# Linear attention, top-2 expert MLP, residual sum and closing layer normalisation

A Trainium2 kernel in raw Bass, and a series of changes to it. Each change is traced through the code, then its result is given.

The kernel takes 2048 tokens in 16 chunks of 128 through linear attention and normalisation, routes each token to two of eight experts, and scatters its rows into expert regions of `zbuf`. A loop over tiles then loads 128 rows at a time into `zin`, runs the expert MLP on the tensor, scalar and vector engines, and places the results by token in `both`. At the end each pair of chunks adds its two expert rows and `zall`, either on the tensor engine in `sum_ps` or on gpsimd and the vector engine in `s1` and `s2`. `bn_stats`, `bn_aggr` and a power of -0.5 give the scale `frs` and shift `fshift`, and the scalar engine, with the vector engine for one chunk, writes `res`, which the sync queue stores. Each engine has its own program, and explicit semaphore counts order them.

## The inputs

The reference program's inputs, by name, type and shape:

~~~text
L0_attn_x: float32 [1, 2048, 128]
L0_attn_Wq: float32 [128, 128]
L0_attn_Wk: float32 [128, 128]
L0_attn_Wv: float32 [128, 128]
L0_attn_Wo: float32 [128, 128]
L0_ffn_router_scale: float32 [128]
L0_ffn_router_w: float32 [128, 8]
L0_ffn_gating_w: float32 [8, 2, 256, 128]
L0_ffn_linear_w: float32 [8, 256, 128]
L0_ffn_per_expert_scale: float32 [8]
~~~

## The kernel

This version passes the check below. Parts that the changes do not touch are left out, as marked.

~~~python
from contextlib import ExitStack
import concourse.bass as bass
from concourse import mybir
from concourse.alu_op_type import AluOpType as ALU
F32 = mybir.dt.float32
F32R = mybir.dt.float32r
I32 = mybir.dt.int32
U32 = mybir.dt.uint32
ACT = mybir.ActivationFunctionType
AX = mybir.AxisListType
P = 128
D = 128
T = 2048
CHUNKS = T // P
GROUP = 4
GROUPS = CHUNKS // GROUP
PAIR = 2
PAIRS = CHUNKS // PAIR
PE_PAIRS = (2, 4, 6)
POOL_PAIRS = (1, 3, 5, 7)
V_CHUNK = CHUNKS - 2
BATCHES = ((0, 1), (1, 3), (3, 5), (5, 7), (7, 8))
H, HD = 16, 8
HE = HD + 1
KV = H * HE * HD
HEADS = [(0, 6), (6, 12), (12, 16)]
E, K, HID = 8, 2, 256
HB = HID // P
REGION = T + P
SPARE = E * REGION
BUFS = 8
FULL = T * K // P
TILES = FULL + E - 1
ROUNDS, REST = divmod(TILES, BUFS)
NSPARE = TILES - FULL
PADS = E + NSPARE
ROW = D + 2
LN_EPS, RMS_EPS, DEN_MIN = 1e-5, 1e-6, 1e-6
BELOW = -3.0e38
CONST = {}
_at = 0
for _name, _n in (("tri", P), ("stri", P), ("ident", P), ("ones", P), ("block", H * HE), ("desc", GROUP * E),
                  ("tok", K * GROUP), ("ebase", E), ("tile", TILES), ("half", GROUP), ("pad", PADS)):
    CONST[_name] = (_at, _at + _n)
    _at += _n
NCONST = _at
class Steps:
    def __init__(self, eng, sem):
        self.eng, self.sem, self.base, self.n = eng, sem, 0, 0
    def start(self, base):
        self.base, self.n = base, 0
    def ready(self, last=0):
        self.eng.wait_ge(self.sem, self.base + self.n - last)
    def did(self, ins):
        ins.then_inc(self.sem, 1)
        self.n += 1
    def chain(self, ins):
        self.did(ins)
        self.ready()
def build(nc, xT, x, wqkv, wo, rw, rscale, pes, gate_w, lin_w, consts, out):
    zbuf = nc.dram_tensor("zbuf", (SPARE + NSPARE * P, ROW), F32, kind="Internal").ap()
    both = nc.dram_tensor("both", (K * T + PADS * P, D), F32, kind="Internal").ap()
    with ExitStack() as ctx:
        def sb(name, shape, dt=F32):
            return ctx.enter_context(nc.sbuf_tensor(name, shape, dt))
        def bank(name, shape):
            return ctx.enter_context(nc.psum_tensor(name, shape, F32))
        def sem(name):
            return ctx.enter_context(nc.semaphore(name))
        C = sb("C", [P, NCONST])
        def const(name):
            a, b = CONST[name]
            return C[:, a:b]
# ... lines 74 to 119 left out
        R = {n: sb("r_" + n, [P, GROUP, E]) for n in names}
# ... lines 121 to 164 left out
        B = [bank(f"bank{i}", [P, 512]) for i in range(8)]
# ... lines 166 to 263 left out
        def is_last(g):
            return isinstance(g, int) and g == GROUPS - 1
        def has_own(g):
            return isinstance(g, int) and g == GROUPS - 2
        def rows_of(g):
            return rows2 if has_own(g) else rows
        def slot_of(g):
            return slot2 if has_own(g) else slot
        def wait_for_rows(eng, g):
            if not has_own(g):
                eng.wait_ge(scattered, 16 * (K * GROUP * (g - 1 if is_last(g) else g) + 1))
        def total_of(g):
            c = slice(PAIR * g, PAIR * g + PAIR)
            return sum_ps[g].rearrange("p (c d) -> p c d", d=D) if g in PE_PAIRS else s2[:, c, :]
        def exists(g, m):
            return not isinstance(g, int) or 0 <= GROUP * g + m < CHUNKS
        def groups(eng, step, start=lambda g: None):
            for m in range(-2, 2):
                step(0, m, None)
# ... lines 283 to 291 left out
        def at(k):
            return slice(k, k + 1) if isinstance(k, int) else bass.ds(k, 1)
        def after(eng, signal, count):
            if not (isinstance(count, int) and count <= 0):
                eng.wait_ge(signal, count)
        def tiles(eng, *stages):
            def step(k, n, rounds=0):
                for lag, stage in stages:
                    if not isinstance(k, int) or 0 <= k - lag < TILES:
                        stage(k - lag, (n - lag) % BUFS, rounds + (n - lag) // BUFS)
            for k in range(REST):
                step(k, k)
            with eng.Fori(0, ROUNDS) as i:
                for b in range(BUFS):
                    step(BUFS * i + (REST + b), REST + b, i)
            for k in range(TILES, TILES + max(lag for lag, _ in stages)):
                step(k, k)
        block = ctx.enter_context(nc.Block())
        @block.sync
        def _(sp):
# ... lines 312 to 320 left out
            def save_z(g):
                if is_last(g):
                    sp.wait_ge(z_done, GROUP * g + GROUP // 2)
                    sp.wait_ge(v_z_done, GROUP // 2)
                else:
                    sp.wait_ge(z_done, GROUP * g + GROUP)
                sp.dma_start(zall[:, bass.ds(GROUP * g, GROUP), :], zs[:, :, :]).then_inc(z_saved, 16)
            def load(g):
                for j in range(GROUP):
                    n = GROUP * g + j
                    sp.wait_ge(qkv_done, n - GROUP + 1)
                    sp.dma_start(xTs[:, j, :], xT[:, bass.ds(n * P, P)]).then_inc(xT_loaded[j], 16)
                if not isinstance(g, int):
                    save_z(g - 2)
# ... lines 335 to 345 left out
            sp.wait_ge(pads_done, 1)
            end = sp.alloc_register("rows_end")
            for e in range(E):
                sp.reg_load(end, cnt_i[0:1, e:e + 1])
                at = sp.snap(end, min_val=0, max_val=SPARE - P)
                sp.dma_start(zbuf[bass.ds(at, P), :], pads[:, e, :]).then_inc(padded, 16)
            sp.dma_start(zbuf[SPARE:, :].rearrange("(b p) r -> p b r", p=P), pads[:, E:, :]).then_inc(padded, 16)
# ... lines 353 to 358 left out
            sp.wait_ge(padded, 16 * (E + 1))
            sp.wait_ge(scattered, 16 * (K * (CHUNKS - GROUP) + 1))
            sp.wait_ge(scattered2, 16 * K * GROUP)
            for b in range(BUFS):
# ... lines 363 to 366 left out
                    sp.reg_load(row, tile_r[0:1, bass.ds(k, 1)])
                    at = sp.snap(row, min_val=0, max_val=SPARE + (NSPARE - 1) * P)
                    sp.wait_ge(placed[b], 16 * i)
                    sp.dma_start(zin[:, b, :], zbuf[bass.ds(at, P), :]).then_inc(zin_loaded[b], 16)
            for k in range(BUFS * ROUNDS, TILES):
                b = k % BUFS
                sp.reg_load(row, tile_r[0:1, k:k + 1])
                at_row = sp.snap(row, min_val=0, max_val=SPARE + (NSPARE - 1) * P)
                sp.wait_ge(placed[b], 16 * ROUNDS)
                sp.dma_start(zin[:, b, :], zbuf[bass.ds(at_row, P), :]).then_inc(zin_loaded[b], 16)
            for b in range(BUFS):
                sp.wait_ge(placed[b], 16 * (ROUNDS + (b < REST)))
            for g in range(PAIRS):
                a = K * g * PAIR * P
                sp.dma_start(pl[:, g * PAIR:(g + 1) * PAIR, :, :].rearrange("p c k d -> p c (k d)"),
                             both[a:a + K * PAIR * P, :].rearrange("(c p k) d -> p c (k d)", p=P, k=K))\
                  .then_inc(pl_loaded[g], 16)
            for g in range(PAIRS):
                sp.wait_ge(res_done, PAIR * (g + 1) - (g == PAIRS - 1))
                if g == PAIRS - 1:
                    sp.wait_ge(res_v_done, 1)
                sp.dma_start(out[g * PAIR * P:(g + 1) * PAIR * P, :].rearrange("(c p) d -> p c d", p=P),
                             res[:, g * PAIR:(g + 1) * PAIR, :]).then_inc(stored, 16)
            sp.wait_ge(stored, 16 * PAIRS)
        @block.gpsimd
        def _(pool):
            pool.dma_start(w_r0[:, :], rw).then_inc(scattered, 16)
            pool.memset(v1[:, :, :], 1.0).then_inc(pool_set_up, 1)
            pool.memset(pads[:, :, :], 0.0).then_inc(pool_set_up, 1)
            pool.wait_ge(c_loaded, 16)
            pool.wait_ge(pool_set_up, 2)
            pool.tensor_copy(pads[:, :, D + 1].bitcast(I32), const("pad"))\
                .then_inc(pads_done, 1)
            def outer(g, m):
                n, s = GROUP * g + m, m % GROUP
                pool.wait_ge(phi_done, n + 1)
                after(pool, pre_done, 3 * (n - GROUP + 1))
                a = v1[:, s, :].rearrange("p (h e) -> p h e", e=HE).unsqueeze(3).to_broadcast([P, H, HE, HD])
                b = qk[:, s, D:2 * D].rearrange("p (h d) -> p h d", d=HD).unsqueeze(2).to_broadcast([P, H, HE, HD])
                pool.tensor_tensor(kv[:, s, :].rearrange("p (h e d) -> p h e d", e=HE, d=HD), a, b,
                                   ALU.mult).then_inc(kv_done, 1)
            def norm_pow(g):
                pool.wait_ge(vare_done, g + 1)
                pool.tensor_tensor(rstd[:, :], vare[:, :], const("half"), ALU.pow).then_inc(rstd_done, 1)
            def rms_pow(g):
                pool.wait_ge(zsqe_done, g + 1)
                pool.tensor_tensor(rrms[:, :], zsqe[:, :], const("half"), ALU.pow).then_inc(rrms_done, 1)
            def scatter(g, part=range(GROUP), of_rank=range(K)):
                pool.wait_ge(route_done, g + 1)
                for j in part:
                    pool.wait_ge(rows_done, GROUP * g + j + 1)
                    for r in of_rank:
                        c = r * GROUP + j
                        pool.indirect_dma_start(
                            zbuf, bass.IndirectOffsetOnAxis(ap=slot_of(g)[:, c:c + 1].bitcast(U32), axis=0),
                            rows_of(g)[:, j, r, :], None)\
                            .then_inc(scattered2 if has_own(g) else scattered, 16)
            def step(g, m, route):
                if route == 0:
# ... lines 426 to 436 left out
            for m in range(-2, 2):
                step(0, m, None)
            for g in range(GROUPS):
                for m in range(2, 6):
                    step(g, m, m - 2 if g else None)
            last = GROUPS - 1
            norm_pow(last)
            scatter(last - 1, (0,), (0,))
            rms_pow(last)
            scatter(last - 1, (0,), (1,))
            scatter(last - 1, (1, 2, 3))
            scatter(last)
            def place(k, b):
                pool.wait_ge(yout_done, k + 1)
                pool.sem_inc(scatter_go, 1)
                pool.indirect_dma_start(
                    both, bass.IndirectOffsetOnAxis(ap=zin[:, b, D + 1:D + 2].bitcast(U32), axis=0),
                    yout[:, b, :], None).then_inc(placed[b], 16)
            with pool.Fori(0, ROUNDS) as i:
                for b in range(BUFS):
                    place(BUFS * i + b, b)
            for k in range(BUFS * ROUNDS, TILES):
                place(k, k % BUFS)
            def power(n):
                a, b = (PAIR * g for g in BATCHES[n])
                pool.wait_ge(fvar_done, n + 1)
                pool.tensor_tensor(frs[:, a:b], fvar[:, a:b], const("half")[:, 0:b - a], ALU.pow)\
                    .then_inc(frs_done, 1)
            def add(g):
                c = slice(PAIR * g, PAIR * g + PAIR)
                pool.wait_ge(pl_loaded[g], 16)
                pool.tensor_tensor(s1[:, c, :], pl[:, c, 0, :], pl[:, c, 1, :], ALU.add).then_inc(s1_done, 1)
            add(1)
            add(3)
            power(0)
            add(5)
            power(1)
            add(7)
            power(2)
            power(3)
            power(4)
        @block.tensor
        def _(pe):
            def project(g, m):
                n = GROUP * g + m
                pe.wait_ge(xT_loaded[m % GROUP], 16 * (g + m // GROUP + 1))
                after(pe, act_in, 3 * n)
                pe.matmul(qkv_ps[:, 0:3 * D], xTs[:, m % GROUP, :], w_qkv[:, :], start=True, stop=True)\
                  .then_inc(qkv_done, 1)
            def prefix(g, m):
                n, s = GROUP * g + m, m % GROUP
                pe.wait_ge(phi_done, n + 1)
                after(pe, oT_done, n - 1)
                pe.transpose(qT_ps, qk[:, s, 0:D], const("ident")).then_inc(qTp_done, 1)
                pe.wait_ge(kv_done, n + 1)
                for b, (h0, h1) in enumerate(HEADS):
                    after(pe, pre_used, 3 * (n - 1) + b + 1 if not isinstance(g, int) or n else 0)
                    c0, c1 = h0 * HE * HD, h1 * HE * HD
                    pe.matmul(pre_ps[b][:, 0:c1 - c0], const("tri"), kv[:, s, c0:c1], start=True, stop=True)\
                      .then_inc(pre_done, 1)
            def state(g, m):
                n, s = GROUP * g + m, m % GROUP
                pe.wait_ge(state_used, n + 1)
                pe.matmul(state_ps, qk[:, s, D:2 * D], v1[:, s, :], start=False, stop=False,
                          skip_group_check=True).then_inc(state_done, 1)
                pe.wait_ge(qT_done, n + 1)
                after(pe, inter_used, n)
                pe.matmul(inter_ps, qT[:, m % 2, :], state_m[:, m % 2, :], start=True, stop=True)\
                  .then_inc(inter_done, 1)
            def turn_o(g, m):
                n = GROUP * g + m
                pe.wait_ge(o_done, n + 1)
                pe.wait_ge(qT_done, n + 2 if exists(g, m + 1) else CHUNKS)
                pe.transpose(oT_ps, o[:, m % 2, :], const("ident")).then_inc(oTp_done, 1)
            def put_out(g, m):
                n = GROUP * g + m
                after(pe, y_used, n)
                pe.matmul(y_ps, const("ident"), xs[:, at(n), :].rearrange("p c d -> p (c d)"),
                          start=True, stop=False)
                pe.wait_ge(oT_done, n + 1)
                pe.matmul(y_ps, oT[:, m % 2, :], w_o[:, :], start=False, stop=True).then_inc(y_done, 1)
            def turn_z(g):
                pe.wait_ge(z_done, GROUP * g + GROUP)
                for i in range(GROUP):
                    t = pe.transpose(turn_ps[:, i * P:(i + 1) * P], zs[:, i, :], const("ident"))
                t.then_inc(zTp_done, 1)
            def logits(g):
                pe.wait_ge(zT_done, g + 1)
                for i in range(GROUP):
                    t = pe.matmul(lg_ps[:, E * i:E * i + E], zT[:, i, :], w_r[:, :], start=True, stop=True)
                t.then_inc(lg_done, 1)
            def turn_last_z():
                pe.wait_ge(z_done, CHUNKS - GROUP // 2)
                for i in range(GROUP // 2):
                    t = pe.transpose(turn_ps[:, i * P:(i + 1) * P], zs[:, i, :], const("ident"))
                t.then_inc(zTp_done, 1)
                pe.wait_ge(v_z_done, GROUP // 2)
                pe.wait_ge(act_in, 3 * CHUNKS)
                for i in range(GROUP // 2, GROUP):
                    t = pe.transpose(qkv_ps[:, i * P:(i + 1) * P], zs[:, i, :], const("ident"))
                t.then_inc(zTp_done, 1)
            def last_logits():
                for i in range(GROUP):
                    if i % (GROUP // 2) == 0:
                        pe.wait_ge(zT_done, GROUPS + i // (GROUP // 2))
                    t = pe.matmul(lg_ps[:, E * i:E * i + E], zT[:, i, :], w_r[:, :], start=True, stop=True)
                t.then_inc(lg_done, 1)
            def ranks(g):
                pe.wait_ge(ind_done, g + 1)
                flat = R["ind"][:, :, :].rearrange("p c e -> p (c e)")
                n = GROUP * E
                pe.matmul(rank_ps[:, 0:n], const("stri"), flat, start=True, stop=True).then_inc(rank_done, 1)
                pe.matmul(rank_ps[:, n:2 * n], const("ones"), flat, start=True, stop=True).then_inc(rank_done, 1)
            def clear_state():
                pe.wait_ge(c_loaded, 16)
                pe.wait_ge(set_up, 1)
                pe.matmul(state_ps, zero[:, 0:P], zero[:, :], start=True, stop=False, skip_group_check=True)\
                  .then_inc(state_zero, 1)
            pe.wait_ge(w_loaded, 16)
            def step(g, m, route):
                if route == 2:
                    if exists(g, m - 1):
                        prefix(g, m - 1)
                    if exists(g, m + 2):
                        project(g, m + 2)
                    pe.wait_ge(qT_done, GROUP * g + m if exists(g, m - 1) else CHUNKS)
                    turn_z(g - 1)
                    if exists(g, m - 1):
                        state(g, m - 1)
                    pe.wait_ge(y_used, GROUP * g + m - 2 if exists(g, m - 3) else CHUNKS)
                    logits(g - 1)
                    if exists(g, m - 2):
# ... lines 569 to 603 left out
            def look_up(k, b):
                pe.reg_load(expert[b % 4], tile_e[0:1, at(k)])
            def expert_of(b):
                return pe.snap(expert[b % 4], min_val=0, max_val=E - 1)
            def turn_in(k, b, rnd):
                pe.wait_ge(zin_loaded[b], 16 * (rnd + 1))
                pe.transpose(zinT_ps[b % 2][:, 0:P], zin[:, b, 0:D], const("ident")).then_inc(zinTp_done, 1)
            def gates(k, b, rnd):
                e = expert_of(b)
                hi, lo = w_hi[:, bass.ds(e, 1), :], w_lo[:, bass.ds(e, 1), :]
                hi, lo = (w.rearrange("p e h -> p (e h)") for w in (hi, lo))
                pe.wait_ge(zin_lo_done, k + 1)
                g = gate_ps[b % 2][:, :]
                pe.matmul(g, zin_hi[:, b % 2, :], hi, start=True, stop=False)
                pe.matmul(g, zin_hi[:, b % 2, :], lo, start=False, stop=False)
                pe.matmul(g, zin_lo[:, b % 2, :], hi, start=False, stop=True).then_inc(gate_done, 1)
                if not isinstance(k, int) or k + 1 < TILES:
                    look_up(k + 1, b + 1)
            def output(k, b, rnd):
                e = expert_of(b)
                pe.wait_ge(actT_done, k + 1)
                for h in range(HB):
                    mm = pe.matmul(yout_ps[b % 2][:, 0:D], actT[:, b % 2, h, :],
                                   w_l[:, bass.ds(e * (HB * D) + h * D, D)], start=(h == 0), stop=(h == HB - 1))
                mm.then_inc(yp_done, 1)
            def turn_act(k, b, rnd):
                pe.wait_ge(act_done, k + 1)
                for h in range(HB):
                    mm = pe.transpose(actT_ps[b % 2][:, h * P:(h + 1) * P], act[:, b % 2, h * P:(h + 1) * P],
                                      const("ident"))
                mm.then_inc(actTp_done, 1)
# ... lines 635 to 641 left out
            pe.wait_ge(yout_done, TILES)
            for g in PE_PAIRS:
                c = slice(PAIR * g, PAIR * g + PAIR)
                pe.matmul(sum_ps[g], const("ident"), zall[:, c, :].rearrange("p c d -> p (c d)"),
                          start=True, stop=False)
            for g in PE_PAIRS:
                c = slice(PAIR * g, PAIR * g + PAIR)
                pe.wait_ge(pl_loaded[g], 16)
                pe.matmul(sum_ps[g], const("ident"), pl[:, c, 0, :], start=False, stop=False)
                pe.matmul(sum_ps[g], const("ident"), pl[:, c, 1, :], start=False, stop=True).then_inc(sum_done, 1)
        @block.scalar
        def _(ac):
            def inputs(g, m):
                n = GROUP * g + m
                ac.wait_ge(qkv_done, n + 1)
                after(ac, phi_done, n - 1)
                ac.activation(eqk[:, m % 2, :], qkv_ps[:, 0:2 * D], ACT.Exp).then_inc(act_in, 1)
                ac.activation(rqk[:, m % 2, :], qkv_ps[:, 0:2 * D], ACT.Relu).then_inc(act_in, 1)
                after(ac, state_done, n - GROUP + 1)
                after(ac, kv_done, n - GROUP + 1)
                ac.activation(v1[:, m % GROUP, :].rearrange("p (h e) -> p h e", e=HE)[:, :, 0:HD],
                              qkv_ps[:, 2 * D:3 * D].rearrange("p (h d) -> p h d", d=HD),
                              ACT.Copy).then_inc(act_in, 1)
            def copy_qT(g, m):
                n = GROUP * g + m
                ac.wait_ge(qTp_done, n + 1)
                after(ac, inter_done, n - 1)
                ac.copy(qT[:, m % 2, :], qT_ps).then_inc(qT_done, 1)
            def copy_oT(g, m):
                n = GROUP * g + m
                ac.wait_ge(oTp_done, n + 1)
                after(ac, y_done, n - 1)
                ac.copy(oT[:, m % 2, :], oT_ps).then_inc(oT_done, 1)
            def copy_y(g, m, aside):
                n, s = GROUP * g + m, m % GROUP
                ac.wait_ge(y_done, n + 1)
                after(ac, negm_done, g + m // GROUP)
                ac.activation(y[:, GROUP if aside else s, :], y_ps, ACT.Identity, accum_out=ysum[:, s:s + 1]).then_inc(y_used, 1)
            def spread(g, chunks=range(GROUP)):
                ac.wait_ge(negm_done, g + 2 if is_last(g) and GROUP - 1 in chunks else g + 1)
                after(ac, y_moved, g)
                for i in chunks:
                    after(ac, ssq_done, GROUP * g + i)
                    ac.activation(junk[:, 0, :], y[:, i, :], ACT.Square, bias=negm[:, i:i + 1],
                                  accum_out=ssq[:, i:i + 1]).then_inc(ssq_done, 1)
            def normalise(g, chunks=range(GROUP)):
                ac.wait_ge(shift_done, g + 1)
                ac.wait_ge(rstd_done, g + 1)
                after(ac, rows_done, GROUP * g)
                ac.wait_ge(z_saved, 16 * (g + 1))
                for i in chunks:
                    ac.activation(zs[:, i, :], y[:, i, :], ACT.Identity, bias=shift[:, i:i + 1],
                                  scale=rstd[:, i:i + 1]).then_inc(z_done, 1)
            def move_y(g):
                ac.wait_ge(z_done, GROUP * g + GROUP)
                ac.wait_ge(y_used, GROUP * g + GROUP + 1)
                ac.copy(y[:, 0, :], y[:, GROUP, :]).then_inc(y_moved, 1)
            def squares(g, chunks=range(GROUP)):
                for i in chunks:
                    ac.wait_ge(z_done, GROUP * g + i + 1)
                    after(ac, zsq_done, GROUP * g + i)
                    ac.activation(junk[:, 1, :], zs[:, i, :], ACT.Square,
                                  accum_out=zsq[:, i:i + 1]).then_inc(zsq_done, 1)
            def copy_zT(g):
                ac.wait_ge(zTp_done, g + 1)
                ac.copy(zT[:, :, :].rearrange("p c t -> p (c t)"), turn_ps[:, :]).then_inc(zT_done, 1)
            def copy_last_zT():
                for half, turned in enumerate((turn_ps, qkv_ps)):
                    chunks = slice(half * GROUP // 2, (half + 1) * GROUP // 2)
                    ac.wait_ge(zTp_done, GROUPS + half)
                    ac.copy(zT[:, chunks, :].rearrange("p c t -> p (c t)"),
                            turned[:, chunks.start * P:chunks.stop * P]).then_inc(zT_done, 1)
            def copy_logits(g):
                ac.wait_ge(lg_done, g + 1)
                ac.copy(lgs[:, :, :].rearrange("p c e -> p (c e)"), lg_ps).then_inc(lgs_done, 1)
            def fill_rows(g):
                if is_last(g):
                    ac.wait_ge(v_z_done, GROUP // 2)
                wait_for_rows(ac, g)
                for i in range(GROUP):
                    ac.activation(rows_of(g)[:, i, :, 0:D], zs[:, i, :].unsqueeze(1).to_broadcast([P, K, D]),
                                  ACT.Copy).then_inc(rows_done, 1)
            def exp_logits(g):
                ac.wait_ge(dlog_done, g + 1)
                ac.activation(R["elog"][:, :, :], R["dlog"][:, :, :], ACT.Exp).then_inc(elog_done, 1)
            def split_weights(i):
                ac.wait_ge(wg_loaded[i], 16)
                for e in range(i * E // GROUP, (i + 1) * E // GROUP):
                    ac.copy(w_hi[:, e, :], w_g[:, e, :]).then_inc(w_hi_done, 1)
            ac.preload_act_table_set("exp_and_others")
            ac.wait_ge(pool_set_up, 1)
            def step(g, m, route):
# ... lines 734 to 772 left out
                if route == 3:
                    if is_last(g):
                        spread(g, (3,))
                    else:
                        fill_rows(g - 1)
                if isinstance(g, int) and g == 0 and m >= 2:
# ... lines 779 to 782 left out
            normalise(last, ahead)
            squares(last, ahead)
            copy_last_zT()
            copy_logits(last)
            exp_logits(last)
            ac.preload_act_table_set("gelu_apprx_tanh_and_others")
            fill_rows(last)
            def split_zin(k, b, rnd):
                ac.wait_ge(zinTp_done, k + 1)
                ac.copy(zin_hi[:, b % 2, :], zinT_ps[b % 2][:, 0:P]).then_inc(zin_hi_done, 1)
            def gelu_gate(k, b, rnd):
                ac.wait_ge(gate_done, k + 1)
                ac.activation(gelu[:, b % 2, :], gate_ps[b % 2][:, 0:HID], ACT.Gelu_apprx_tanh).then_inc(gelu_done, 1)
            def copy_actT(k, b, rnd):
                ac.wait_ge(actTp_done, k + 1)
                ac.copy(actT[:, b % 2, :, :].rearrange("p h t -> p (h t)"), actT_ps[b % 2][:, 0:HID])\
                  .then_inc(actT_done, 1)
            tiles(ac, (0, split_zin), (1, gelu_gate), (2, copy_actT))
            for n, (first, end) in enumerate(BATCHES):
                ac.wait_ge(fshift_done, n + 1)
                ac.wait_ge(frs_done, n + 1)
                for g in range(first, end):
                    for j in range(PAIR):
                        i = PAIR * g + j
                        if i != V_CHUNK:
                            ac.activation(res[:, i, :], total_of(g)[:, j, :], ACT.Identity, bias=fshift[:, i:i + 1],
                                          scale=frs[:, i:i + 1]).then_inc(res_done, 1)
        @block.vector
        def _(ve):
            st = Steps(ve, dve_steps)
            ve.memset(zero[:, :], 0.0).then_inc(set_up, 1)
            ve.wait_ge(c_loaded, 16)
            ve.tensor_copy(tok[:, :], const("tok")).then_inc(set_up, 1)
            ve.wait_ge(wr_loaded, 32)
            ve.wait_ge(scattered, 16)
            ve.wait_ge(z_saved, 16)
            ve.tensor_scalar(w_r[:, :], w_r0[:, :], w_rs[:, 0:1], None, ALU.mult).then_inc(set_up, 1)
            st.chain(ve.tensor_copy(base[:, 0, :], const("ebase")))
            lead = st.n
            def heads(t, n=H):
                return t.rearrange("p (h e) -> p h e", e=HE)
            def features(g, m):
                n, s = GROUP * g + m, m % GROUP
                ve.wait_ge(act_in, 3 * (n + 1))
                after(ve, state_done, n - GROUP + 1)
                after(ve, kv_done, n - GROUP + 1)
                ve.scalar_tensor_tensor(out=qk[:, s, :], in0=eqk[:, m % 2, :], scalar=1.0, in1=rqk[:, m % 2, :],
                                        op0=ALU.min, op1=ALU.add).then_inc(phi_done, 1)
            def mask_state(g, m):
                n = GROUP * g + m
                if isinstance(g, int) and n < 1:
                    ve.wait_ge(state_zero, 1)
                else:
                    ve.wait_ge(state_done, n)
                after(ve, inter_done, n - 1)
                ve.tensor_tensor(state_m[:, m % 2, :], state_ps, const("block"), ALU.mult).then_inc(state_used, 1)
            def attend(g, m, between):
                n, s = GROUP * g + m, m % GROUP
                q = qk[:, s, 0:D].rearrange("p (h d) -> p h d", d=HD)
                for b, (h0, h1) in enumerate(HEADS):
                    ve.wait_ge(pre_done, 3 * n + b + 1)
                    if b == 0:
# ... lines 845 to 847 left out
                    ve.tensor_tensor(
                        prod[:, h0 * HE * HD:h1 * HE * HD].rearrange("p (h e d) -> p h e d", e=HE, d=HD),
                        pre_ps[b][:, 0:cols].rearrange("p (h e d) -> p h e d", e=HE, d=HD),
                        q[:, h0:h1, :].unsqueeze(2).to_broadcast([P, nh, HE, HD]), ALU.mult).then_inc(pre_used, 1)
                    between(b)
                ve.wait_ge(pre_used, 3 * (n + 1))
# ... lines 854 to 867 left out
                ve.wait_ge(inter_used, n + 1)
                ve.tensor_scalar(den[:, :], heads(num2[:, :])[:, :, HD], DEN_MIN, None, ALU.max).then_inc(den_done, 1)
                between(6)
                ve.wait_ge(den_done, n + 1)
# ... lines 872 to 875 left out
                ve.tensor_tensor(o[:, m % 2, :].rearrange("p (h d) -> p h d", d=HD), heads(num2[:, :])[:, :, 0:HD],
                                 rden[:, :].unsqueeze(2).to_broadcast([P, H, HD]), ALU.mult).then_inc(o_done, 1)
                between(8)
            def by_token(t):
                return t.unsqueeze(2).to_broadcast([P, GROUP, E])
            def by_rank(t):
                return t.unsqueeze(1).to_broadcast([P, K, GROUP, E])
            def tt(out, a, b, op, last=0):
                st.ready(last)
                st.did(ve.tensor_tensor(out, a, b, op))
            def ts(out, a, s1, s2, op0, op1=None, last=0):
                st.ready(last)
                st.did(ve.tensor_scalar(out, a, s1, s2, op0) if op1 is None else
                       ve.tensor_scalar(out, a, s1, s2, op0, op1))
            def reduce(out, a, op, last=0):
                st.ready(last)
                st.did(ve.tensor_reduce(out, a, AX.X, op))
            def inverse(out, a, last=0):
                st.ready(last)
                st.did(ve.reciprocal(out, a))
            def copy(out, a, last=0):
                st.ready(last)
                st.did(ve.tensor_copy(out, a))
            desc = const("desc").rearrange("p (c e) -> p c e", e=E)
            A = {n: t[:, :, :] for n, t in R.items()} | {n: t[:, :] for n, t in R1.items()}
            rank_of, tot_of = rank[:, 0], rank[:, 1]
            def mean(g, a, b):
                ve.wait_ge(y_used, GROUP * g + b)
                ve.tensor_scalar(negm[:, a:b], ysum[:, a:b], -1.0 / D, None, ALU.mult).then_inc(negm_done, 1)
            def mean_and_variance(g, i):
                if i == 1:
                    mean(g, 0, GROUP)
                if i == 4:
                    ve.wait_ge(ssq_done, GROUP * g + GROUP)
                    ve.tensor_scalar(vare[:, :], ssq[:, :], 1.0 / D, LN_EPS, ALU.mult, ALU.add)\
                      .then_inc(vare_done, 1)
                if i == 8:
                    ve.wait_ge(rstd_done, g + 1)
                    ve.wait_ge(negm_done, g + 2 if is_last(g) else g + 1)
                    ve.tensor_tensor(shift[:, :], negm[:, :], rstd[:, :], ALU.mult).then_inc(shift_done, 1)
            def choose(g, i):
                if i == 1:
# ... lines 918 to 920 left out
                    else:
                        ve.wait_ge(zsq_done, GROUP * g + GROUP)
                    ve.tensor_scalar(zsqe[:, :], zsq[:, :], D * RMS_EPS, None, ALU.add).then_inc(zsqe_done, 1)
                if i == 3:
                    ve.wait_ge(lgs_done, g + 1)
# ... lines 926 to 993 left out
            def normalise_behind():
                ve.wait_ge(shift_done, GROUPS)
                ve.wait_ge(rows_done, CHUNKS - GROUP)
                ve.wait_ge(z_saved, 16 * GROUPS)
                for i in behind:
                    ve.tensor_scalar(zs[:, i, :], y[:, i, :], rstd[:, i:i + 1], shift[:, i:i + 1], ALU.mult,
                                     ALU.add).then_inc(v_z_done, 1)
            def squares_behind():
                for i in behind:
                    ve.wait_ge(v_z_done, i - GROUP // 2 + 1)
                    if i > GROUP // 2:
                        ve.wait_ge(v_zsq_done, i - GROUP // 2)
                    ve.scalar_tensor_tensor(out=junk[:, 0, :], in0=zs[:, i, :], scalar=1.0, in1=zs[:, i, :],
                                            op0=ALU.mult, op1=ALU.mult,
                                            accum_out=zsq[:, i:i + 1]).then_inc(v_zsq_done, 1)
            parts = (mean_and_variance, lambda g, i: None, choose, weigh_and_place)
            def step(g, m, route):
                def between(i):
                    if route == 2 and i == 5 and is_last(g):
                        mean(g, 0, GROUP - 1)
                    if route is not None:
                        parts[route](g - 1, i)
# ... lines 1016 to 1033 left out
            ROUTE_STEPS = 12 + 21
# ... lines 1035 to 1052 left out
            for by, nxt in ((1, cumA), (2, cumB), (4, cumC)):
                st.did(ve.tensor_copy(nxt[:, 0:by], cum[:, 0:by]))
                st.chain(ve.tensor_tensor(nxt[:, by:E], cum[:, by:E], cum[:, 0:E - by], ALU.add))
                cum = nxt
            st.chain(ve.tensor_scalar(skip[:, :], ntile[:, :], float(-P), float(REGION), ALU.mult, ALU.add))
            a, b = CONST["tile"]
            num_t = C[0:1, a:b]
            tt(past[:, :, :], cum[0:1, :].unsqueeze(1).to_broadcast([1, TILES, E]),
               num_t.unsqueeze(2).to_broadcast([1, TILES, E]), ALU.is_le)
            st.ready()
            tt(pskip[:, :, :], past[:, :, :], skip[0:1, :].unsqueeze(1).to_broadcast([1, TILES, E]), ALU.mult)
            st.ready()
            st.chain(ve.tensor_reduce(te_f[:, :], past[:, :, :], AX.X, ALU.add))
            st.chain(ve.tensor_reduce(tr_f[:, :], pskip[:, :, :], AX.X, ALU.add))
            st.chain(ve.tensor_scalar(te_g[:, :], te_f[:, :], float(E - 1), None, ALU.min))
            st.chain(ve.tensor_copy(tile_e[:, :], te_g[:, :]))
            st.chain(ve.scalar_tensor_tensor(out=tr_g[:, :], in0=num_t, scalar=float(P), in1=tr_f[:, :],
                                             op0=ALU.mult, op1=ALU.add))
            ve.tensor_copy(tile_r[:, :], tr_g[:, :]).then_inc(table_done, 1)
            ve.wait_ge(table_done, 1)
# ... lines 1073 to 1076 left out
            def rest_zin(k, b, rnd):
                ve.wait_ge(zin_hi_done, k + 1)
                ve.tensor_tensor(zin_lo[:, b % 2, :], zinT_ps[b % 2][:, 0:P], zin_hi[:, b % 2, :].bitcast(F32),
                                 ALU.subtract).then_inc(zin_lo_done, 1)
            def activate(k, b, rnd):
                ve.wait_ge(gelu_done, k + 1)
                ve.scalar_tensor_tensor(out=act[:, b % 2, :], in0=gelu[:, b % 2, :], scalar=zin[:, b, D:D + 1],
                                        in1=gate_ps[b % 2][:, HID:2 * HID], op0=ALU.mult, op1=ALU.mult)\
                  .then_inc(act_done, 1)
            def take(k, b, rnd):
                ve.wait_ge(yp_done, k + 1)
                ve.tensor_copy(yout[:, b, :], yout_ps[b % 2][:, 0:D]).then_inc(yout_done, 1)
            tiles(ve, (0, rest_zin), (3, take), (1, activate))
            ve.wait_ge(z_saved, 16 * (GROUPS + 1))
            def total(g):
                c = slice(PAIR * g, PAIR * g + PAIR)
                if g in POOL_PAIRS:
                    ve.wait_ge(s1_done, POOL_PAIRS.index(g) + 1)
                else:
                    ve.wait_ge(pl_loaded[g], 16)
                    ve.tensor_tensor(s1[:, c, :], pl[:, c, 0, :], pl[:, c, 1, :], ALU.add).then_inc(s1v_done, 1)
                    ve.wait_ge(s1v_done, 1)
                ve.tensor_tensor(s2[:, c, :], s1[:, c, :], zall[:, c, :], ALU.add).then_inc(s2_done, 1)
            def statistics(g):
                if g in PE_PAIRS:
                    ve.wait_ge(sum_done, PE_PAIRS.index(g) + 1)
                else:
                    ve.wait_ge(s2_done, sum(h not in PE_PAIRS for h in range(g + 1)))
                for j in range(PAIR):
                    ve.bn_stats(fstat[:, PAIR * g + j, :], total_of(g)[:, j, :]).then_inc(fstat_done, 1)
            def aggregate(g):
                ve.wait_ge(fstat_done, PAIR * (g + 1))
                for i in range(PAIR * g, PAIR * g + PAIR):
                    ve.bn_aggr(fmv[:, i, :], fstat[:, i, :]).then_inc(fmv_done, 1)
            def variances(n):
                a, b = (PAIR * g for g in BATCHES[n])
                ve.wait_ge(fmv_done, b)
                ve.tensor_scalar(fvar[:, a:b], fmv[:, a:b, 1], LN_EPS, None, ALU.add).then_inc(fvar_done, 1)
            def shifts(n):
                a, b = (PAIR * g for g in BATCHES[n])
                ve.wait_ge(frs_done, n + 1)
                ve.scalar_tensor_tensor(out=fshift[:, a:b], in0=fmv[:, a:b, 0], scalar=-1.0, in1=frs[:, a:b],
                                        op0=ALU.mult, op1=ALU.mult).then_inc(fshift_done, 1)
            ends = [end for _, end in BATCHES]
            for g in range(PAIRS + 1):
                if g < PAIRS and g not in PE_PAIRS:
                    total(g)
                if g:
                    aggregate(g - 1)
                if g < PAIRS:
                    statistics(g)
                if g in ends:
                    variances(ends.index(g))
                if g - 1 in ends:
                    shifts(ends.index(g - 1))
            for n in range(len(ends)):
                if ends[n] + 1 > PAIRS:
                    shifts(n)
            ve.wait_ge(fshift_done, len(BATCHES))
            ve.tensor_scalar(res[:, V_CHUNK, :], s2[:, V_CHUNK, :], frs[:, V_CHUNK:V_CHUNK + 1],
                             fshift[:, V_CHUNK:V_CHUNK + 1], ALU.mult, ALU.add).then_inc(res_v_done, 1)
def constants():
    import numpy as np
    c = np.zeros((P, NCONST), np.float32)
    i = np.arange(P)
    def put(name, v):
        a, b = CONST[name]
        c[:, a:b] = v
    put("tri", i[:, None] <= i[None, :])
    put("stri", i[:, None] < i[None, :])
    put("ident", np.eye(P))
    put("ones", 1.0)
    put("block", (i[:, None] // HD) == (np.arange(H * HE)[None, :] // HE))
    put("desc", np.tile(E - np.arange(E), GROUP)[None, :])
    put("tok", K * i[:, None] + (np.arange(K)[:, None] + K * P * np.arange(GROUP)[None, :]).reshape(1, -1))
    put("ebase", (np.arange(E) * REGION)[None, :])
    put("tile", np.arange(TILES)[None, :])
    put("half", -0.5)
    put("pad", K * T + i[:, None] + P * np.arange(PADS)[None, :])
    return c
def kernel(**inputs):
# ... lines 1158 to 1177 left out
    args = [nc.dram_tensor("in_" + k, v.shape, F32, kind="ExternalInput").ap() for k, v in arrays.items()]
    out = nc.dram_tensor("out_0", (T, D), F32, kind="ExternalOutput").ap()
# ... lines 1180 to 1183 left out
~~~

## The check

Each version is built for the chip and then run in the instruction-level simulator with its race detector on. The run must end, and the outputs must be finite and agree with the reference within bounds. A version can fail by a data race (a PSUM bank conflict among them), a semaphore race, a deadlock, NaN or inf, wrong values, a read of memory that it has not written, or a refusal by the build. The simulator fills memory that was never written with NaN and refuses most reads of bytes that still belong to an earlier tile.

## Change 1, to the kernel above

~~~diff
--- before.py
+++ after.py
@@ -16,10 +16,9 @@
 GROUPS = CHUNKS // GROUP
 PAIR = 2
 PAIRS = CHUNKS // PAIR
-PE_PAIRS = (2, 4, 6)
-POOL_PAIRS = (1, 3, 5, 7)
-V_CHUNK = CHUNKS - 2
-BATCHES = ((0, 1), (1, 3), (3, 5), (5, 7), (7, 8))
+PE_PAIRS = (3, 5, 7)
+POOL_PAIRS = (1, 2, 4, 6)
+V_PAIR = PAIRS - 1
 H, HD = 16, 8
 HE = HD + 1
 KV = H * HE * HD
@@ -382,9 +381,10 @@
                              both[a:a + K * PAIR * P, :].rearrange("(c p k) d -> p c (k d)", p=P, k=K))\
                   .then_inc(pl_loaded[g], 16)
             for g in range(PAIRS):
-                sp.wait_ge(res_done, PAIR * (g + 1) - (g == PAIRS - 1))
-                if g == PAIRS - 1:
-                    sp.wait_ge(res_v_done, 1)
+                if g == V_PAIR:
+                    sp.wait_ge(res_v_done, PAIR)
+                else:
+                    sp.wait_ge(res_done, PAIR * (g + 1))
                 sp.dma_start(out[g * PAIR * P:(g + 1) * PAIR * P, :].rearrange("(c p) d -> p c d", p=P),
                              res[:, g * PAIR:(g + 1) * PAIR, :]).then_inc(stored, 16)
             sp.wait_ge(stored, 16 * PAIRS)
@@ -457,24 +457,19 @@
                     place(BUFS * i + b, b)
             for k in range(BUFS * ROUNDS, TILES):
                 place(k, k % BUFS)
-            def power(n):
-                a, b = (PAIR * g for g in BATCHES[n])
-                pool.wait_ge(fvar_done, n + 1)
-                pool.tensor_tensor(frs[:, a:b], fvar[:, a:b], const("half")[:, 0:b - a], ALU.pow)\
-                    .then_inc(frs_done, 1)
+            def power(g):
+                c = slice(PAIR * g, PAIR * g + PAIR)
+                pool.wait_ge(fvar_done, g + 1)
+                pool.tensor_tensor(frs[:, c], fvar[:, c], const("half")[:, 0:PAIR], ALU.pow).then_inc(frs_done, 1)
             def add(g):
                 c = slice(PAIR * g, PAIR * g + PAIR)
                 pool.wait_ge(pl_loaded[g], 16)
                 pool.tensor_tensor(s1[:, c, :], pl[:, c, 0, :], pl[:, c, 1, :], ALU.add).then_inc(s1_done, 1)
-            add(1)
-            add(3)
-            power(0)
-            add(5)
-            power(1)
-            add(7)
-            power(2)
-            power(3)
-            power(4)
+            for g in range(PAIRS + 2):
+                if g in POOL_PAIRS:
+                    add(g)
+                if g >= 2:
+                    power(g - 2)
         @block.tensor
         def _(pe):
             def project(g, m):
@@ -798,15 +793,13 @@
                 ac.copy(actT[:, b % 2, :, :].rearrange("p h t -> p (h t)"), actT_ps[b % 2][:, 0:HID])\
                   .then_inc(actT_done, 1)
             tiles(ac, (0, split_zin), (1, gelu_gate), (2, copy_actT))
-            for n, (first, end) in enumerate(BATCHES):
-                ac.wait_ge(fshift_done, n + 1)
-                ac.wait_ge(frs_done, n + 1)
-                for g in range(first, end):
-                    for j in range(PAIR):
-                        i = PAIR * g + j
-                        if i != V_CHUNK:
-                            ac.activation(res[:, i, :], total_of(g)[:, j, :], ACT.Identity, bias=fshift[:, i:i + 1],
-                                          scale=frs[:, i:i + 1]).then_inc(res_done, 1)
+            for g in range(V_PAIR):
+                ac.wait_ge(fshift_done, g + 1)
+                ac.wait_ge(frs_done, g + 1)
+                for j in range(PAIR):
+                    i = PAIR * g + j
+                    ac.activation(res[:, i, :], total_of(g)[:, j, :], ACT.Identity, bias=fshift[:, i:i + 1],
+                                  scale=frs[:, i:i + 1]).then_inc(res_done, 1)
         @block.vector
         def _(ve):
             st = Steps(ve, dve_steps)
@@ -1095,7 +1088,7 @@
                 else:
                     ve.wait_ge(pl_loaded[g], 16)
                     ve.tensor_tensor(s1[:, c, :], pl[:, c, 0, :], pl[:, c, 1, :], ALU.add).then_inc(s1v_done, 1)
-                    ve.wait_ge(s1v_done, 1)
+                    ve.wait_ge(s1v_done, sum(h not in PE_PAIRS + POOL_PAIRS for h in range(g + 1)))
                 ve.tensor_tensor(s2[:, c, :], s1[:, c, :], zall[:, c, :], ALU.add).then_inc(s2_done, 1)
             def statistics(g):
                 if g in PE_PAIRS:
@@ -1108,33 +1101,31 @@
                 ve.wait_ge(fstat_done, PAIR * (g + 1))
                 for i in range(PAIR * g, PAIR * g + PAIR):
                     ve.bn_aggr(fmv[:, i, :], fstat[:, i, :]).then_inc(fmv_done, 1)
-            def variances(n):
-                a, b = (PAIR * g for g in BATCHES[n])
-                ve.wait_ge(fmv_done, b)
-                ve.tensor_scalar(fvar[:, a:b], fmv[:, a:b, 1], LN_EPS, None, ALU.add).then_inc(fvar_done, 1)
-            def shifts(n):
-                a, b = (PAIR * g for g in BATCHES[n])
-                ve.wait_ge(frs_done, n + 1)
-                ve.scalar_tensor_tensor(out=fshift[:, a:b], in0=fmv[:, a:b, 0], scalar=-1.0, in1=frs[:, a:b],
+            def variances(g):
+                c = slice(PAIR * g, PAIR * g + PAIR)
+                ve.wait_ge(fmv_done, PAIR * (g + 1))
+                ve.tensor_scalar(fvar[:, c], fmv[:, c, 1], LN_EPS, None, ALU.add).then_inc(fvar_done, 1)
+            def shifts(g):
+                c = slice(PAIR * g, PAIR * g + PAIR)
+                ve.wait_ge(frs_done, g + 1)
+                ve.scalar_tensor_tensor(out=fshift[:, c], in0=fmv[:, c, 0], scalar=-1.0, in1=frs[:, c],
                                         op0=ALU.mult, op1=ALU.mult).then_inc(fshift_done, 1)
-            ends = [end for _, end in BATCHES]
-            for g in range(PAIRS + 1):
+            for g in range(PAIRS + 2):
                 if g < PAIRS and g not in PE_PAIRS:
                     total(g)
-                if g:
+                if 1 <= g <= PAIRS:
                     aggregate(g - 1)
                 if g < PAIRS:
                     statistics(g)
-                if g in ends:
-                    variances(ends.index(g))
-                if g - 1 in ends:
-                    shifts(ends.index(g - 1))
-            for n in range(len(ends)):
-                if ends[n] + 1 > PAIRS:
-                    shifts(n)
-            ve.wait_ge(fshift_done, len(BATCHES))
-            ve.tensor_scalar(res[:, V_CHUNK, :], s2[:, V_CHUNK, :], frs[:, V_CHUNK:V_CHUNK + 1],
-                             fshift[:, V_CHUNK:V_CHUNK + 1], ALU.mult, ALU.add).then_inc(res_v_done, 1)
+                if 1 <= g <= PAIRS:
+                    variances(g - 1)
+                if g >= 2:
+                    shifts(g - 2)
+            ve.wait_ge(fshift_done, PAIRS)
+            for j in range(PAIR):
+                i = PAIR * V_PAIR + j
+                ve.tensor_scalar(res[:, i, :], total_of(V_PAIR)[:, j, :], frs[:, i:i + 1], fshift[:, i:i + 1],
+                                 ALU.mult, ALU.add).then_inc(res_v_done, 1)
 def constants():
     import numpy as np
     c = np.zeros((P, NCONST), np.float32)
~~~

The change redraws `PE_PAIRS` and `POOL_PAIRS`, replaces the `BATCHES` of the final normalisation by one step per pair, and gives the whole last pair of `res` to the vector engine. Two things are to be checked: whether every wait in the interleaved `add`, `power`, `total` and `shifts` is met by an increment not queued behind it, and whether each store waits for all writers of its `res` pair.

On gpsimd the loop issues `add(1)`, `add(2)`, `power(0)`, `power(1)`, `add(4)`, `power(2)`, `power(3)`, `add(6)`, then `power(4)` to `power(7)`. `power(h)` waits for `fvar_done` at h+1, which the vector engine's `variances(h)` raises in its step h+1; `shifts(h)`, which needs `power(h)`, stands in step h+2. `total(1)` and `total(2)` need adds that precede every power. `total(4)` needs `add(4)`, behind `power(1)` and so behind `variances(1)` of step 2. `total(6)` needs `add(6)`, behind `power(3)` and so behind `variances(3)` of step 4. Every awaited increment depends on earlier vector work, and on loads and matmuls that wait for none of these steps, so no circle closes.

The scalar loop covers pairs 0 to 6 and raises `res_done` 14 times, two per pair; stores 0 to 6 wait for 2, 4, up to 14. Both chunks of pair 7 are written by the vector engine, and that store waits for `res_v_done` at 2. `total_of(7)` has the vector engine as its only reader, while pairs 3 and 5 reach the scalar engine through `fshift_done`, after their `bn_stats`. Every store follows all its writers.

Verdict: it passes the check.

Result: the version passed the check.

## Change 2, on top of change 1

~~~diff
--- before.py
+++ after.py
@@ -18,7 +18,7 @@
 PAIRS = CHUNKS // PAIR
 PE_PAIRS = (3, 5, 7)
 POOL_PAIRS = (1, 2, 4, 6)
-V_PAIR = PAIRS - 1
+V_CHUNK = CHUNKS - 2
 H, HD = 16, 8
 HE = HD + 1
 KV = H * HE * HD
@@ -381,10 +381,9 @@
                              both[a:a + K * PAIR * P, :].rearrange("(c p k) d -> p c (k d)", p=P, k=K))\
                   .then_inc(pl_loaded[g], 16)
             for g in range(PAIRS):
-                if g == V_PAIR:
-                    sp.wait_ge(res_v_done, PAIR)
-                else:
-                    sp.wait_ge(res_done, PAIR * (g + 1))
+                sp.wait_ge(res_done, PAIR * (g + 1) - (g == PAIRS - 1))
+                if g == PAIRS - 1:
+                    sp.wait_ge(res_v_done, 1)
                 sp.dma_start(out[g * PAIR * P:(g + 1) * PAIR * P, :].rearrange("(c p) d -> p c d", p=P),
                              res[:, g * PAIR:(g + 1) * PAIR, :]).then_inc(stored, 16)
             sp.wait_ge(stored, 16 * PAIRS)
@@ -793,13 +792,14 @@
                 ac.copy(actT[:, b % 2, :, :].rearrange("p h t -> p (h t)"), actT_ps[b % 2][:, 0:HID])\
                   .then_inc(actT_done, 1)
             tiles(ac, (0, split_zin), (1, gelu_gate), (2, copy_actT))
-            for g in range(V_PAIR):
+            for g in range(PAIRS):
                 ac.wait_ge(fshift_done, g + 1)
                 ac.wait_ge(frs_done, g + 1)
                 for j in range(PAIR):
                     i = PAIR * g + j
-                    ac.activation(res[:, i, :], total_of(g)[:, j, :], ACT.Identity, bias=fshift[:, i:i + 1],
-                                  scale=frs[:, i:i + 1]).then_inc(res_done, 1)
+                    if i != V_CHUNK:
+                        ac.activation(res[:, i, :], total_of(g)[:, j, :], ACT.Identity, bias=fshift[:, i:i + 1],
+                                      scale=frs[:, i:i + 1]).then_inc(res_done, 1)
         @block.vector
         def _(ve):
             st = Steps(ve, dve_steps)
@@ -1122,10 +1122,8 @@
                 if g >= 2:
                     shifts(g - 2)
             ve.wait_ge(fshift_done, PAIRS)
-            for j in range(PAIR):
-                i = PAIR * V_PAIR + j
-                ve.tensor_scalar(res[:, i, :], total_of(V_PAIR)[:, j, :], frs[:, i:i + 1], fshift[:, i:i + 1],
-                                 ALU.mult, ALU.add).then_inc(res_v_done, 1)
+            ve.tensor_scalar(res[:, V_CHUNK, :], total_of(PAIRS - 1)[:, 0, :], frs[:, V_CHUNK:V_CHUNK + 1],
+                             fshift[:, V_CHUNK:V_CHUNK + 1], ALU.mult, ALU.add).then_inc(res_v_done, 1)
 def constants():
     import numpy as np
     c = np.zeros((P, NCONST), np.float32)
~~~

The change splits the last pair of `res`, giving chunk `V_CHUNK` to the vector engine and the other to the scalar engine, and rewrites the store waits to match. Two things are to be checked: whether the thresholds on `res_done` and `res_v_done` equal the increments that precede each store, and whether both engines read `total_of(PAIRS - 1)` only after its sums are complete.

The scalar loop makes 8 trips of two chunks and skips i = `V_CHUNK` = 14, so `res_done` rises 15 times. Stores 0 to 6 wait for 2 to 14, which chunks 0 to 13 supply; the last waits for 16 - 1 = 15 and for `res_v_done` at 1, which the one vector write supplies. The thresholds equal the increments.

`statistics(7)` waits for `sum_done` at 3, raised by the last matmul into `sum_ps[7]`. `aggregate(7)`, `variances(7)`, `power(7)` and `shifts(7)` follow, and both engines wait for `fshift_done` at 8, so the sums are complete when read.

That same count releases both readers together. The vector engine reads `total_of(PAIRS - 1)[:, 0, :]` and the scalar engine reads `total_of(7)[:, 1, :]`, with no wait between them. Pair 7 is in `PE_PAIRS`, so these are two 512-byte halves of one matmul output, inside one PSUM bank on all four quadrants. By the Trainium skill's PSUM page, two engines reading one bank and quadrant at once collide even at disjoint columns, and the hardware does not arbitrate. The two reads race.

Verdict: it fails with a data race.

Result: the version failed with a data race.

~~~text
PsumBankConflict: PSUM bank conflict (core 0): Activation READ(bank2) and the earlier DVE READ(bank2) both use PSUM bank 2, partitions 0-31, and nothing orders them: the earlier instruction is DVE instruction #533 and engine Activation is only synchronized with DVE instructions through #532. Two engines may not access one 2048-byte PSUM bank within the same 32-partition quadrant at the same time, reads included and whether or not their bytes overlap (here partitions 0-127 on DVE and 0-127 on Activation): the bank is one single-ported RAM per partition and the hardware does not arbitrate. On trn2 the NEFF runs to completion and NRT reports TRAINIUM_NC_ERROR_TYPE_PSUM_COLLISION (NRT_EXEC_COMPLETED_WITH_ERR, code 1004), a colliding read can return corrupted data and a colliding Activation or DVE write is mostly dropped; measured for every pairing of a PE write, an Activation read or write and a DVE read or write in one block, clean across quadrants and across banks. Order the two with a semaphore wait, or put them on different banks. (neuron-cc's scheduler fences such pairs, in a pass concourse does not run; Tile serializes the accesses to each PSUM bank.)
[cut]
~~~

## Change 3, on top of change 1

~~~diff
--- before.py
+++ after.py
@@ -381,10 +381,9 @@
                              both[a:a + K * PAIR * P, :].rearrange("(c p k) d -> p c (k d)", p=P, k=K))\
                   .then_inc(pl_loaded[g], 16)
             for g in range(PAIRS):
-                if g == V_PAIR:
-                    sp.wait_ge(res_v_done, PAIR)
-                else:
-                    sp.wait_ge(res_done, PAIR * (g + 1))
+                sp.wait_ge(res_done, PAIR * (g + 1) - (g == PAIRS - 1))
+                if g == PAIRS - 1:
+                    sp.wait_ge(res_v_done, 1)
                 sp.dma_start(out[g * PAIR * P:(g + 1) * PAIR * P, :].rearrange("(c p) d -> p c d", p=P),
                              res[:, g * PAIR:(g + 1) * PAIR, :]).then_inc(stored, 16)
             sp.wait_ge(stored, 16 * PAIRS)
~~~

The change makes the store loop wait on `res_done` for every pair, with one fewer for the last, and on `res_v_done` at 1 for the last pair. Two things are to be checked: whether the scalar engine's loop raises `res_done` to every value awaited, and whether `res_v_done` at 1 covers every vector write to the stored chunks.

The scalar engine's final loop is `for g in range(V_PAIR):` with `V_PAIR` = 7, and each trip issues two activations that raise `res_done` by 1. It adds 7 × 2 = 14 and its program ends. The store loop now asks for `PAIR * (g + 1) - (g == PAIRS - 1)`: 2, 4, up to 14 for g = 0 to 6, all of which are reached, and 16 - 1 = 15 for g = 7.

Chunks 14 and 15 are written by the vector engine, which raises `res_v_done` to 2 and leaves `res_done` alone. The sync queue therefore stands at `res_done` 14 against 15. The scalar loop that would add the missing one is finished and waits for nothing further, so the count stays there. The eighth store is never issued, `stored` stops at 7 × 16 = 112 of 128, and the sync program cannot end.

The line after it, `sp.wait_ge(res_v_done, 1)`, is a second fault: it covers one of the two vector writes to pair 7. The queue is already parked in front of it, so the missing increment decides first.

Verdict: it deadlocks.

Result: the version deadlocked.

~~~text
DeadlockException: Deadlock detected!
simulate(): machine quiescent with 5 timeline(s) still parked — deadlock:
  The program has branches, so an instruction said to be still to come may never run.
  Core 0: SP is stuck at I-497 (EventSemaphore, just before kernel.py:387): res_done (Sem210) is 14 and must be >= 15. Everything found on this core that adds to it has run; ACT I-2418 (Activation, kernel.py:800) is the last in program order.
  Core 0: PE is stuck at I-3450 (EventSemaphore, just after kernel.py:645): barrier_Pool_Activation_PE_DVE_SP_release (Sem97) is 0 and must be >= 1. PL I-3457 (EventSemaphore) would add 4, but comes 1 instruction after I-3456, where PL is stuck.
[cut]
~~~
